# A change to a kernel

A Trainium2 kernel in raw Bass. Each change is traced through the code before it is run; then its result is given, and at the end why.

## The inputs

The reference program's inputs, by name, type and shape:

~~~text
x: float32 [3327, 128]
adj: float32 [3327, 3327]
L0_gnn_W: float32 [128, 256]
L1_gnn_W1: float32 [128, 128]
L1_gnn_b1: float32 [128]
L1_gnn_W2: float32 [128, 128]
L1_gnn_b2: float32 [128]
L1_gnn_W3: float32 [128, 128]
L1_gnn_b3: float32 [128]
L1_gnn_g1: float32 [128]
L1_gnn_be1: float32 [128]
L1_gnn_g2: float32 [128]
L1_gnn_be2: float32 [128]
L1_gnn_g3: float32 [128]
L1_gnn_be3: float32 [128]
L2_gnn_weight: float32 [128, 128]
L2_gnn_bias: float32 [128]
L3_gnn_gat_W: float32 [3, 128, 128]
L3_gnn_gat_a: float32 [3, 256, 1]
L3_gnn_edge_Wih: float32 [384, 128]
L3_gnn_edge_Whh: float32 [384, 128]
L3_gnn_edge_bih: float32 [384]
L3_gnn_edge_bhh: float32 [384]
L3_gnn_node_Wih: float32 [384, 128]
L3_gnn_node_Whh: float32 [384, 128]
L3_gnn_node_bih: float32 [384]
L3_gnn_node_bhh: float32 [384]
~~~

## The kernel

This version passes the check below. Parts that the changes do not touch are left out, as marked.

~~~python
from contextlib import ExitStack
import concourse.bass as bass
from concourse import mybir
ALU = mybir.AluOpType
ACT = mybir.ActivationFunctionType
F32 = mybir.dt.float32
BF16 = mybir.dt.bfloat16
I16 = mybir.dt.int16
AXX = mybir.AxisListType.X
N = 3327
P = 128
D = 128
T = -(-N // P)
W = 256
B = T * P // W
IT = W // P
HALF = T // 2
HEADS = 3
V = 2 * HEADS
# ... lines 20 to 27 left out
NMAX = float(STEP * (MSHIFT - 1))
TINY = 1e-30
# ... lines 30 to 36 stand in the diff
    def at(self, k, base=0):
        return self.r * (2 * k) + (base + k * self.c)
    def cols(self, k):
        return bass.ds(self.at(k), k)
def sweep(eng, step):
    step(Block(0), None)
    with eng.Fori(0, (B - 1) // 2) as r:
        step(Block(1, r), Block(0, r))
        step(Block(2, r), Block(1, r))
    step(None, Block(B - 1))
def sweep_three(eng, step, turn=lambda r: None):
    step(Block(0), None, None)
    step(Block(1), Block(0), None)
    with eng.Fori(0, (B - 3) // 2) as r:
        turn(r)
        step(Block(2, r), Block(1, r), Block(0, r))
        step(Block(3, r), Block(2, r), Block(1, r))
    turn(0)
    step(Block(B - 1), Block(B - 2), Block(B - 3))
    step(None, Block(B - 1), Block(B - 2))
    step(None, None, Block(B - 1))
def build(nc, adjt, diag, xrow, xcol, consts, rows, gru, gru_rows, ident, edge_gru, out):
    ctx = ExitStack()
    with ctx:
        def sb(name, shape, dt=F32):
            return ctx.enter_context(nc.sbuf_tensor(name, shape, dt))
        def sem(name):
            return ctx.enter_context(nc.semaphore(name))
        ring = sb("ring", [P, 2, T, W])
        X = sb("X", [P, T, D])
        res_eo = sb("res_eo", [P, T, D])
        xt_es = sb("xt_es", [P, T * D])
        FW = sb("FW", [P, 2, T * D])
        HW = sb("HW", [P, T, HEADS * D])
        region_m = sb("region_m", [P, T * W])
# ... lines 72 to 78 stand in the diff
        e_f = sb("e_f", [P, T, V])
        nbits = sb("nbits", [P, T, V])
# ... lines 81 to 85 left out
        gat_wt = cst[:, C_GWT:C_GWT + HEADS * D]
        gat_a = cst[:, C_GA:C_GA + V]
# ... lines 88 to 100 stand in the diff
        o += T * 9
        uneg = region_t[:, o:o + T * 9].bitcast(BF16).rearrange("p (t k) -> p t k", k=3 * V)
        assert o + T * 9 <= T * D
        mask5 = region_m[:, :].bitcast(BF16).rearrange("p (h s t c) -> p h s t c", h=2, s=2, t=HALF)
        mask6 = region_m[:, :].bitcast(I16).rearrange("p (k t c) -> p k t c", k=2, t=T)
# ... lines 106 to 112 stand in the diff
        def stg(k):
            return stage[:, k * W:(k + 1) * W]
        xs, zs, xTs, ys, gn, gt = (stg(k) for k in (0, 1, 2, 3, 6, 7))
        gates = stage[:, 4 * W:6 * W].rearrange("p (i c) -> p i c", i=IT)
# ... lines 117 to 120 left out
        def two(ap):
            return ap.rearrange("p (i f) -> p i f", i=IT)
        sd = small[:, 0:4].rearrange("p (i k) -> p i k", i=IT)
        rec = small[:, 4:6]
        drec = small[:, 6:8]
        bs = small[:, 8:20].rearrange("p (i k) -> p i k", i=IT)
        mv = small[:, 20:24].rearrange("p (i k) -> p i k", i=IT)
# ... lines 128 to 133 stand in the diff
        small_e = small[:, 33:45].rearrange("p (i v) -> p i v", i=IT)
        cell = small[:, 45:46]
        negsum = small[:, 48:48 + T]
        negtot, negall = small[:, 74:75], small[:, 75:76]
        flag = small[:, 76:77].bitcast(mybir.dt.int32)
        def ps(name, banks=1):
            return ctx.enter_context(nc.psum_tensor(name, [P, 512 * banks], F32))
        Z = [ps("Z0"), ps("Z1")]
        TP, HB, HC, ST = ps("TP"), ps("HB"), ps("HC"), ps("ST")
        E = ps("E", 2).rearrange("p (i c) -> p i c", i=IT)
        NUMB = [(Z[0], Z[1]), (E[:, 0, :], E[:, 1, :])]
# ... lines 145 to 155 stand in the diff
        s_dve = sem("dve_half_done")
# ... lines 157 to 159 left out
        s_a = sem("closing_a_done")
        s_var = sem("to_sqrt")
        s_std = sem("sqrt_done")
        s_d1 = sem("rows_ready")
        s_b = sem("rows_transposed")
        s_xt = sem("xTs_ready")
        s_cc = sem("closing_c_done")
        s_d2 = sem("operand_ready")
        s_u = sem("u_parts_ready")
# ... lines 169 to 181 stand in the diff
        s_flag = sem("flag_ready")
        s_eos = sem("edge_gru_stored")
# ... lines 184 to 188 left out
        s_nk = sem("negk_ready")
# ... lines 190 to 195 stand in the diff
        s_w2 = sem("neg_weights_ready")
# ... lines 197 to 201 left out
        s_es = sem("heads_summed")
# ... lines 203 to 210 left out
        def wait(eng, semaphore, value):
            if not (isinstance(value, int) and value <= 0):
                eng.wait_ge(semaphore, value)
        def alone(eng):
            eng.nop(nofuse=True)
# ... lines 216 to 219 left out
            def link(self, ins):
                ins.then_inc(self.sem, 1)
                self.done += 1
                self.eng.wait_ge(self.sem, self.turn + self.done)
            def sweep(self, step, per):
                step(Block(0), None)
                before = self.done
                with self.eng.Fori(0, (B - 1) // 2) as r:
                    self.turn = r * per
                    step(Block(1, r), Block(0, r))
                    step(Block(2, r), Block(1, r))
                self.turn = 0
                assert self.done - before == per, (self.done - before, per)
                self.done = before + per * ((B - 1) // 2)
                step(None, Block(B - 1))
            def sweep_three(self, step, per):
                def turn(r):
                    if isinstance(r, int):
                        self.turn = 0
                        assert self.done - self.before == per, (self.done - self.before, per)
                        self.done = self.before + per * ((B - 3) // 2)
                    else:
                        self.before = self.done
                        self.turn = r * per
                sweep_three(self.eng, step, turn)
        def slot(p, blk):
            return (p * B + blk.c) % 2
        def uses(p, blk, k=0):
            return blk.r * 16 + 16 * ((p * B + blk.c) // 2 + 1)
        def g(p, blk, k, more=0):
            return blk.at(k, k * p * B + more)
        block = ctx.enter_context(nc.Block())
        @block.sync
        def _(sp):
            sp.dma_start(cst, consts).then_inc(s_c, 16)
            sp.dma_start(FW[:, 0, :], xrow).then_inc(s_x, 16)
# ... lines 256 to 263 stand in the diff
                        sp.wait_ge(s_pe, pe_wait(h))
                    if dve_wait is not None:
                        alone(sp)
                        sp.wait_ge(*dve_wait(h))
                    src = adjt[bass.ds(blk.at(1), 1), :, h * HALF:(h + 1) * HALF, :]
# ... lines 269 to 272 left out
            for p in range(7):
# ... lines 274 to 281 left out
                for c in range(2):
# ... lines 283 to 286 left out
                    elif p == 5:
                        load(p, Block(c), pe_wait(Block(c)))
                    else:
                        load(p, Block(c), pe_wait(Block(c)),
                             {1: lambda h: (s_dve, 2 * B), 2: lambda h: (s_neg, 2 * B)}.get(p))
                with sp.Fori(0, (B - 3) // 2) as r:
                    load(p, Block(2, r), pe_wait(Block(2, r)), dve_wait(Block(2, r)))
                    load(p, Block(3, r), pe_wait(Block(3, r)), dve_wait(Block(3, r)))
                last = Block(B - 1)
                load(p, last, pe_wait(last), dve_wait(last))
# ... lines 297 to 304 stand in the diff
        @block.tensor
# ... lines 306 to 312 stand in the diff
            last.then_inc(s_wa, 1)
            pe.wait_ge(s_x, 32)
            def main(p, blk, t0, t1):
                zz_ = Z[slot(p, blk)][:, 0:W]
                for t in range(t0, t1):
                    if t in (0, HALF):
                        pe.wait_ge(arrived[slot(p, blk)][t // HALF], uses(p, blk))
                    f = X[:, t, :] if p == 5 else FW[:, p % 2, t * D:(t + 1) * D]
                    mm = pe.matmul(zz_, f, ring[:, slot(p, blk), t, :], start=t == 0, stop=t == T - 1)
                    if t in (HALF - 1, T - 1):
                        mm.then_inc(s_pe, 1)
            def step_a(p, blk):
                pe.wait_ge(s_zs, g(p, blk, 1, 1))
                if p == 0:
                    pe.wait_ge(s_dve, blk.at(2, 2))
                    for i in range(IT):
# ... lines 329 to 336 stand in the diff
                    for i in range(IT):
                        last = pe.transpose(two(tp)[:, i, :], zs[:, i * P:(i + 1) * P], idn[:, :])
                    last.then_inc(s_a, 1)
            def step_b(p, blk):
                pe.wait_ge(s_d1, g(p, blk, 1, 1))
                for i in range(IT):
                    last = pe.transpose(two(hb)[:, i, :], xs[:, i * P:(i + 1) * P], idn[:, :])
                last.then_inc(s_b, 1)
            def step_c(p, blk):
                if p == 3:
                    wgt = cst[:, C_W4:C_W4 + D]
                elif p < 3:
                    wgt = cst[:, C_W1 + p * D:C_W1 + (p + 1) * D]
                pe.wait_ge(s_xt, g(p, blk, 1, 1))
                for i in range(IT):
                    lhs = xTs[:, i * P:(i + 1) * P]
                    if p == 4:
# ... lines 354 to 405 stand in the diff
                if h == 0:
                    wait(pe, s_e5, blk.at(1))
                for t in range(HALF):
                    for i in range(IT):
                        for s, u in ((0, upos), (1, uneg)):
                            first = h == 0 and t == 0 and i == 0 and s == 0
# ... lines 412 to 416 left out
            def step5(mb, eb):
# ... lines 418 to 421 left out
                if mb:
                    logits(mb, 0)
                    if mb.c:
                        main(5, mb, HALF, T)
# ... lines 426 to 450 stand in the diff
                                     HW[:, half * HALF + t, h * D:(h + 1) * D], weight[:, buf, t, :],
                                     start=first and h % 2 == 0 and t == 0,
                                     stop=half == 1 and t == HALF - 1, skip_group_check=True)
                return last
            def step6(_, wb, sb_):
                for c in range(V):
                    half, h = divmod(c, HEADS)
# ... lines 458 to 464 stand in the diff
                                for n in range(HEADS):
                                    k = wb.at(V, half * HEADS + n + 1)
                                    products(wb, half, HEADS + n, 0, (s_tm2, k), (s_w2, k), False)\
                                        .then_inc(s_c2, 1)
                    if sb_ and c == 1:
                        pe.wait_ge(s_ev, sb_.at(1, 1))
                        alone(pe)
                        pe.wait_ge(s_es, sb_.at(1, 1))
                        for n in range(HEADS):
                            for i in range(IT):
                                last = pe.transpose(two(hsum[n])[:, i, :], heads_t[:, n, i * P:(i + 1) * P],
                                                    idn[:, :])
                        last.then_inc(s_tr, 1)
# ... lines 478 to 486 stand in the diff
                        last = pe.transpose(two(tp)[:, i, :], ys[:, i * P:(i + 1) * P], idn[:, :])
# ... lines 488 to 501 stand in the diff
            def copy_z(p, blk):
# ... lines 503 to 505 left out
                act.activation(zs, Z[slot(p, blk)][:, 0:W], ACT.Copy).then_inc(s_zs, 1)
            def copy_xt(p, blk):
                act.wait_ge(s_b, g(p, blk, 1, 1))
                act.activation(xTs, hb, ACT.Copy).then_inc(s_xt, 1)
            for p in range(5):
# ... lines 511 to 517 left out
                def step(mb, eb):
                    if p == 1 and mb:
                        negatives(mb, 0)
                        if not eb:
                            negatives(mb, 1)
                    if not eb:
                        return
                    copy_z(p, eb)
                    if p == 0:
                        act.wait_ge(s_var, eb.at(2, 1))
                        act.activation(std[:, 0:4], small[:, 0:4], ACT.Sqrt).then_inc(s_std, 1)
                    for k in range(1 if p == 0 else 0, VAR[p]):
                        act.wait_ge(s_var, eb.at(VAR[p], vbase[p] + k + 1))
                        act.activation(std[:, 0:2], mv[:, :, 1], ACT.Sqrt, bias=eps).then_inc(s_std, 1)
                    copy_xt(p, eb)
                    if p == 1 and mb:
                        negatives(mb, 1)
                sweep(act, step)
            def gate_functions(n, E):
# ... lines 537 to 543 stand in the diff
                if not eb:
                    return
                act.wait_ge(s_cc, g(5, eb, 1))
                act.activation(xs, X[:, eb.cols(IT), :].rearrange("p i f -> p (i f)"), ACT.Copy)\
                    .then_inc(s_d1, 1)
                copy_z(5, eb)
                copy_xt(5, eb)
                gate_functions(lambda k: eb.at(1, k), E)
# ... lines 552 to 561 stand in the diff
                    last = act.activation(pow_i[:, buf, t, :], negk[:, v % HEADS, :], ACT.Relu,
                                          bias=nbits[:, tt, v:v + 1])
                return last
            def step6(xb, wb, sb_):
                for c in range(V):
                    half, h = divmod(c, HEADS)
# ... lines 568 to 577 stand in the diff
                        alone(act)
                        if c < 2:
# ... lines 580 to 585 stand in the diff
                                                  scale=nneg[:, tt, h:h + 1])
                        last.then_inc(s_cd, 1)
                    if wb and c % HEADS == HEADS - 1:
                        with act.If(any_negative):
                            act.wait_ge(s_c6, wb.at(V, c + 1))
                            for n in range(HEADS):
                                powers(half, HEADS + n, 0).then_inc(s_t2, 1)
                                act.wait_ge(s_c2, wb.at(V, half * HEADS + n + 1))
                            alone(act)
                    if sb_ and c == 1:
                        act.wait_ge(s_c6, sb_.at(V, V))
                        bank = NUMB[sb_.c % 2]
                        act.activation(stage[:, 5 * W:7 * W], bank[0][:, 0:2 * W], ACT.Copy)
# ... lines 599 to 638 stand in the diff
                    pool.wait_ge(s_mx, blk.at(HEADS, h + 1))
                    alone(pool)
# ... lines 641 to 644 left out
                    pool.tensor_scalar(negk[:, h, :], negk[:, h, :], -128.0 * STEP, 128.0 * (STEP * MSHIFT + 127),
                                       ALU.mult, ALU.add).then_inc(s_nk, 1)
            sweep_three(pool, spread)
        @block.vector
        def _(dve):
            q = Links(dve, s_q)
            link = q.link
            dve.memset(ones[:, :], 1.0).then_inc(s_init, 1)
            dve.memset(eps, EPS).then_inc(s_init, 1)
# ... lines 654 to 661 stand in the diff
                for i in range(IT):
# ... lines 663 to 676 left out
            def rows(buf, blk):
                return buf[:, blk.cols(IT), :]
            def f_rows(p, blk):
# ... lines 680 to 691 stand in the diff
                dve.wait_ge(s_a, blk.at(1, 1))
                link(dve.tensor_tensor(sd[:, :, 0:1], E[:, :, 3 * D:3 * D + 1],
# ... lines 694 to 756 left out
            def operand(p, blk):
                dve.wait_ge(s_cc, g(p, blk, 1, 1))
                if p == 4:
                    alone(dve)
                    dve.tensor_copy(rows(HW, blk), E[:, :, 0:3 * D])
                    alone(dve)
                    dve.tensor_copy(rows(uraw, blk), E[:, :, 3 * D:3 * D + V]).then_inc(s_d2, 1)
                    return
                if p == 0:
                    alone(dve)
                    dve.tensor_copy(rows(res_eo, blk), two(hc))
                for i in range(IT):
                    st = dve.tensor_scalar(FW[:, (p + 1) % 2, bass.ds(blk.at(W, i * D), D)], two(hc)[:, i, :],
                                           norm[:, bass.ds(blk.at(IT, i), 1), 1 if p == 3 else 0], None, ALU.mult)
                st.then_inc(s_d2, 1)
# ... lines 772 to 784 stand in the diff
                    dve.wait_ge(s_na, 1)
                    dve.tensor_scalar(flag, negall, 0.0, None, ALU.is_gt).then_inc(s_flag, 1)
            dve.wait_ge(s_d2, 5 * B)
            tmp = region_m[:, 0:T * V].rearrange("p (t v) -> p t v", v=V)
            def three_parts(src, parts):
                for k in range(3):
                    link(dve.tensor_copy(parts(k), src))
                    if k < 2:
                        link(dve.tensor_tensor(src, src, parts(k), ALU.subtract))
            dve.wait_ge(s_cc, 5 * B)
# ... lines 795 to 800 left out
            def masks5(blk, h):
                dve.wait_ge(arrived[slot(5, blk)][h], uses(5, blk))
                wait(dve, s_s5, blk.at(2, h - 1))
                src = ring[:, slot(5, blk), h * HALF:(h + 1) * HALF, :]
                dve.tensor_scalar(mask5[:, h, 0], src, 0.0, None, ALU.is_gt)
                dve.tensor_scalar(mask5[:, h, 1], src, 0.0, None, ALU.is_lt).then_inc(s_m5, 1)
            def read_logits(blk):
                dve.wait_ge(s_s5, blk.at(2, 2))
                link(dve.tensor_reduce(small_e, ST[:, 0:IT * 3 * V].rearrange("p (i k v) -> p i v k", i=IT, k=3),
# ... lines 810 to 826 stand in the diff
                if eb:
                    read_logits(eb)
# ... lines 829 to 836 stand in the diff
            link(dve.tensor_scalar(tmp, e_f[:, :, :], LOG2E, NMAX, ALU.mult, ALU.min))
# ... lines 838 to 841 left out
            dve.scalar_tensor_tensor(out=nbits[:, :, :], in0=tmp, scalar=-LN2_LO, in1=nbits[:, :, :],
                                     op0=ALU.mult, op1=ALU.add).then_inc(s_ex, 1)
            dve.wait_ge(s_f, 1)
# ... lines 845 to 849 left out
            link(dve.tensor_copy(tmp, e_f[:, :, :]))
# ... lines 851 to 862 stand in the diff
                dve.wait_ge(arrived[slot(6, blk)][half], uses(6, blk))
                tiles = slice(half * HALF, (half + 1) * HALF)
                dve.tensor_scalar(mask6[:, blk.c % 2, tiles, :], ring[:, slot(6, blk), tiles, :], 0.0, -1.0,
                                  ALU.is_gt, ALU.mult).then_inc(s_mk, 1)
# ... lines 867 to 890 left out
            def weigh(blk, c):
                half, h = divmod(c, HEADS)
                tiles = slice(half * HALF, (half + 1) * HALF)
                dve.wait_ge(s_t, blk.at(V, c + 1))
# ... lines 895 to 900 stand in the diff
                dve.wait_ge(arrived[slot(6, blk)][1], uses(6, blk))
# ... lines 902 to 952 left out
            def step6(xb, wb, sb_):
                for c in range(V):
# ... lines 955 to 967 left out
                    if wb and h == HEADS - 1:
# ... lines 969 to 971 left out
                        dve.wait_ge(s_dve, wb.at(2, 2 * B + half))
                        alone(dve)
# ... lines 974 to 985 stand in the diff
                    xi = X[:, bass.ds(blk.at(IT, i), 1), :].rearrange("p i f -> p (i f)")
# ... lines 987 to 1008 left out
def kernel(x, adj, L0_gnn_W, L1_gnn_W1, L1_gnn_b1, L1_gnn_W2, L1_gnn_b2, L1_gnn_W3, L1_gnn_b3,
# ... lines 1010 to 1016 left out
    def arr(a):
        return np.asarray(a)
# ... lines 1019 to 1033 left out
    consts = np.concatenate(
        [w0[:, :D].T, w0[:, D:].T, arr(L1_gnn_W1), arr(L1_gnn_W2), arr(L1_gnn_W3), arr(L2_gnn_weight),
         gw.transpose(1, 0, 2).reshape(D, -1), gw.transpose(2, 0, 1).reshape(D, -1),
# ... lines 1037 to 1053 stand in the diff
    nc = bacc.Bacc("TRN2", target_bir_lowering=False, num_devices=1)
    args = {k: nc.dram_tensor(k + "_dram", v.shape, F32, kind="ExternalInput").ap() for k, v in arrays.items()}
    out = nc.dram_tensor("out_dram", (NP_, D), F32, kind="ExternalOutput").ap()
    edge_gru = nc.dram_tensor("edge_gru_dram", (P, T, D), F32, kind="Internal").ap()
    build(nc, edge_gru=edge_gru, out=out, **args)
    r = run_bass_kernel_spmd(nc, [{k + "_dram": v for k, v in arrays.items()}], core_ids=[0])
    return r.results[0]["out_dram"][:N]
~~~

## The check

Each version is built for the chip and then run in the instruction-level simulator with its race detector on. The run must end, and the outputs must be finite and agree with the reference within bounds. A version can fail by a data race, a semaphore race, a deadlock, NaN or inf, wrong values, a read of memory that it has not written, or a refusal by the build. The simulator fills memory that was never written with NaN and refuses most reads of bytes that still belong to an earlier tile.

## Change 1, to the kernel above

~~~diff
--- before.py
+++ after.py
@@ -30,7 +30,9 @@
 C_WAB, C_W1, C_W4, C_GW, C_GWT, C_GA = 0, 256, 640, 768, 1152, 1536
 C_GB = C_GA + 6
 C_END = C_GB + 7 * D
-R_B, R_BIH, R_BHH, R_END = 0, 384, 768, 1152
+BK = 6
+R_B, R_GRU, R_END = 0, 3 * D, 3 * D + 4 * D
+RF = R_END // 2
 class Block:
     def __init__(self, c, r=0):
         self.c, self.r = c, r
@@ -72,7 +74,7 @@
         region_t = sb("region_t", [P, T * D])
         stage = sb("stage", [P, 2048])
         idn = sb("idn", [P, P])
-        ones = sb("ones", [P, P])
+        ones = sb("ones", [P, P], BF16)
         dg = sb("dg", [P, T])
         norm = sb("norm", [P, T, 2])
         small = sb("small", [P, 80])
@@ -88,13 +90,13 @@
         wa = region_m[:, C_END:C_END + V]
         def gb(k):
             return cst[:, C_GB + k * D:C_GB + (k + 1) * D]
-        brow = region_t[0:1, 0:R_END]
-        wih = region_t[:, R_END:R_END + 3 * D]
-        whh = region_t[:, R_END + 3 * D:R_END + 6 * D]
-        o = R_END + 6 * D
+        brow = region_t[0:BK, 0:RF].bitcast(BF16)
+        wih = region_t[:, RF:RF + 3 * D]
+        whh = region_t[:, RF + 3 * D:RF + 6 * D]
+        o = RF + 6 * D
         xts = region_t[:, o:o + W]
-        colsum = region_t[:, o + W:o + 3 * W].rearrange("p (h c) -> p h c", h=2)
-        o += 3 * W
+        colsum = region_t[:, o + W:o + 5 * W].rearrange("p (k h c) -> p k h c", k=2, h=2)
+        o += 5 * W
         uraw = region_t[:, o:o + T * V].rearrange("p (t v) -> p t v", v=V)
         o += T * V
         upos = region_t[:, o:o + T * 9].bitcast(BF16).rearrange("p (t k) -> p t k", k=3 * V)
@@ -106,7 +108,10 @@
         cand = res_eo[:, :, :].rearrange("p t f -> p (t f)").bitcast(I16)\
             .rearrange("p (k t c) -> p k t c", k=2, t=HALF)
         eo7 = region_m[:, 0:T * D].rearrange("p (t f) -> p t f", t=T)
-        dump = HW[:, :, :].rearrange("p t f -> p (t f)")[:, 0:HALF * W].rearrange("p (t c) -> p t c", t=HALF)
+        hw_flat = HW[:, :, :].rearrange("p t f -> p (t f)")
+        dump = hw_flat[:, 0:HALF * W].rearrange("p (t c) -> p t c", t=HALF)
+        split = hw_flat[0:BK, 0:3 + R_END]
+        split_p = hw_flat[0:BK, R_END + 8:R_END + 8 + RF].bitcast(BF16)
         pow_i = region_t[:, :].bitcast(I16).rearrange("p (k t c) -> p k t c", k=2, t=HALF)
         pow_b = region_t[:, :].bitcast(BF16).rearrange("p (k t c) -> p k t c", k=2, t=HALF)
         weight = FW[:, :, :].rearrange("p k (t c) -> p k t c", t=HALF)
@@ -128,6 +133,7 @@
         std = small[:, 24:28]
         rstd = small[:, 28:30]
         eps = small[:, 30:31]
+        one = small[:, 77:78]
         diag1 = small[:, 31:33]
         zz = small[:, 33:39].rearrange("p (i h) -> p i h", i=IT)
         rz = small[:, 39:45].rearrange("p (i h) -> p i h", i=IT)
@@ -145,11 +151,13 @@
         tp, hb, hc = (x[:, 0:W] for x in (TP, HB, HC))
         DEN = [ST, TP]
         hsum = [hb, HB[:, W:2 * W], hc]
-        GATE = [E, (Z[0], Z[1])]
+        E_TILES = [E[:, i, :] for i in range(IT)]
+        GATE = [E_TILES, Z]
         s_c = sem("constants_in")
         s_x = sem("x_in")
         s_g = sem("edge_weights_in")
         s_n = sem("node_weights_in")
+        s_nr = sem("node_rows_split")
         arrived = [[sem(f"arrived_{s}{h}") for h in range(2)] for s in range(2)]
         s_init = sem("init_done")
         s_pe = sem("pe_half_done")
@@ -169,13 +177,14 @@
         s_m5 = sem("sign_masks_ready")
         s_s5 = sem("logits_half_done")
         s_e5 = sem("logits_read")
-        s_sig = sem("sigmoid_done")
+        s_sig = sem("gates_done")
         s_th = sem("to_tanh")
         s_tn = sem("tanh_done")
         s_go = sem("gru_done")
         s_ex = sem("to_exp")
         s_f = sem("exp_done")
         s_fp = sem("f_parts_ready")
+        s_hw = sem("hw_scaled")
         s_neg = sem("negatives_summed")
         s_nt = sem("negatives_total")
         s_na = sem("negatives_reduced")
@@ -190,6 +199,7 @@
         s_t = sem("powers_ready")
         s_tm = sem("powers_masked")
         s_w = sem("weights_ready")
+        s_z6 = sem("powers_multiplied")
         s_c6 = sem("chunk_done")
         s_t2 = sem("neg_powers_ready")
         s_tm2 = sem("neg_powers_masked")
@@ -256,8 +266,8 @@
             sp.dma_start(xt_es[:, :], xcol).then_inc(s_x, 16)
             sp.dma_start(dg[:, :], diag).then_inc(s_c, 16)
             sp.dma_start(idn[:, :], ident).then_inc(s_c, 16)
-            sp.dma_start(brow, rows).then_inc(s_c, 16)
-            sp.dma_start(region_t[:, R_END:R_END + 6 * D], gru[0]).then_inc(s_g, 16)
+            sp.dma_start(split, rows).then_inc(s_c, 16)
+            sp.dma_start(region_t[:, RF:RF + 6 * D], gru[0]).then_inc(s_g, 16)
             def load(p, blk, pe_wait=None, dve_wait=None):
                 for h in range(2):
                     if pe_wait is not None:
@@ -297,8 +307,8 @@
             sp.wait_ge(s_es, B + 1)
             sp.wait_ge(s_eos, 16)
             sp.dma_start(eo7, edge_gru).then_inc(s_n, 16)
-            sp.dma_start(region_t[0:1, 0:6 * D], gru_rows).then_inc(s_n, 16)
-            sp.dma_start(region_t[:, R_END:R_END + 6 * D], gru[1]).then_inc(s_n, 16)
+            sp.dma_start(split[:, 0:3 + 4 * D], gru_rows).then_inc(s_n, 16)
+            sp.dma_start(region_t[:, RF:RF + 6 * D], gru[1]).then_inc(s_n, 16)
             sp.wait_ge(s_fin, 1)
             sp.dma_start(out.rearrange("(t p) f -> p t f", p=P), res_eo[:, :, :]).then_inc(s_out, 16)
             sp.wait_ge(s_out, 16)
@@ -306,7 +316,7 @@
         def _(pe):
             pe.wait_ge(s_c, 64)
             pe.wait_ge(s_g, 16)
-            pe.wait_ge(s_init, 4)
+            pe.wait_ge(s_init, 5)
             for h in range(HEADS):
                 last = pe.matmul(ST[:, 2 * h:2 * h + 2], gat_wt[:, h * D:(h + 1) * D],
                                  gat_a[:, 2 * h:2 * h + 2], start=True, stop=True)
@@ -329,8 +339,8 @@
                         s = slice(i * P, (i + 1) * P)
                         pe.matmul(E[:, i, 0:2 * D], xts[:, s], wab, start=True, stop=True)
                         pe.matmul(E[:, i, 2 * D:3 * D], zs[:, s], wab[:, D:2 * D], start=True, stop=True)
-                        pe.matmul(E[:, i, 3 * D:3 * D + 1], colsum[:, 0, s], ones[:, 0:1], start=True, stop=False)
-                        last = pe.matmul(E[:, i, 3 * D:3 * D + 1], colsum[:, 1, s], ones[:, 0:1],
+                        pe.matmul(E[:, i, 3 * D:3 * D + 1], colsum[:, blk.c % 2, 0, s], one, start=True, stop=False)
+                        last = pe.matmul(E[:, i, 3 * D:3 * D + 1], colsum[:, blk.c % 2, 1, s], one,
                                          start=False, stop=True)
                     last.then_inc(s_a, 1)
                 else:
@@ -354,52 +364,54 @@
                         pe.matmul(E[:, i, 0:3 * D], lhs, gat_w, start=True, stop=True)
                         last = pe.matmul(E[:, i, 3 * D:3 * D + V], lhs, wa, start=True, stop=True)
                     else:
-                        last = pe.matmul(two(hc)[:, i, :], lhs, wgt, start=i == 0, stop=p == 3,
+                        if p < 3:
+                            pe.matmul(two(hc)[:, i, :], ones[0:BK, :], brow[:, R_B + p * D:R_B + (p + 1) * D],
+                                      start=i == 0, stop=False, skip_group_check=True)
+                        last = pe.matmul(two(hc)[:, i, :], lhs, wgt, start=p == 3 and i == 0, stop=True,
                                          skip_group_check=True)
-                        if p < 3:
-                            last = pe.matmul(two(hc)[:, i, :], ones[0:1, :],
-                                             brow[:, R_B + p * D:R_B + (p + 1) * D],
-                                             start=False, stop=True, skip_group_check=True)
                 last.then_inc(s_cc, 1)
             pe.wait_ge(s_was, 1)
-            def step(p, mb, eb):
-                main(p, mb, 0, 9)
+            def step(p, mb, eb, cb):
+                main(p, mb, 0, 3)
+                if eb:
+                    step_a(p, eb)
+                if cb:
+                    step_c(p, cb)
+                main(p, mb, 3, 23)
+                if eb:
+                    step_b(p, eb)
+                main(p, mb, 23, T)
+            def seam(p):
+                mb, eb, cb = Block(0), Block(B - 1), Block(B - 2)
+                pe.wait_ge(s_d2, p * B + B - 2)
+                main(p + 1, mb, 0, 3)
                 step_a(p, eb)
-                main(p, mb, 9, 18)
+                step_c(p, cb)
+                main(p + 1, mb, 3, T - 2 * IT)
                 step_b(p, eb)
-                main(p, mb, 18, T)
-                step_c(p, eb)
-            def seam(p):
-                mb, eb = Block(0), Block(B - 1)
                 pe.wait_ge(s_d2, p * B + B - 1)
-                main(p + 1, mb, 0, 9)
-                step_a(p, eb)
-                main(p + 1, mb, 9, 18)
-                step_b(p, eb)
-                main(p + 1, mb, 18, T - IT)
+                main(p + 1, mb, T - 2 * IT, T - IT)
                 step_c(p, eb)
                 pe.wait_ge(s_d2, (p + 1) * B)
                 main(p + 1, mb, T - IT, T)
             main(0, Block(0), 0, T)
             for p in range(5):
-                with pe.Fori(0, (B - 1) // 2) as r:
-                    step(p, Block(1, r), Block(0, r))
-                    step(p, Block(2, r), Block(1, r))
+                step(p, Block(1), Block(0), None)
+                with pe.Fori(0, (B - 3) // 2) as r:
+                    step(p, Block(2, r), Block(1, r), Block(0, r))
+                    step(p, Block(3, r), Block(2, r), Block(1, r))
+                step(p, Block(B - 1), Block(B - 2), Block(B - 3))
                 seam(p)
-            def gru_products(bias, E):
+            def gru_products(E):
                 for i in range(IT):
                     s = slice(i * P, (i + 1) * P)
-                    pe.matmul(E[i][:, 0:3 * D], zs[:, s], wih, start=True, stop=False, skip_group_check=True)
-                    pe.matmul(E[i][:, 0:2 * D], xTs[:, s], whh[:, 0:2 * D], start=False, stop=False,
+                    pe.matmul(E[i][:, 0:4 * D], ones[0:BK, :], brow[:, R_GRU:R_GRU + 4 * D], start=True, stop=False,
                               skip_group_check=True)
-                    pe.matmul(E[i][:, 3 * D:4 * D], xTs[:, s], whh[:, 2 * D:3 * D], start=False, stop=False,
+                    pe.matmul(E[i][:, 0:3 * D], zs[:, s], wih, start=False, stop=False, skip_group_check=True)
+                    pe.matmul(E[i][:, 0:2 * D], xTs[:, s], whh[:, 0:2 * D], start=False, stop=True,
                               skip_group_check=True)
-                    pe.matmul(E[i][:, 0:3 * D], ones[0:1, :], bias[:, 0:3 * D], start=False, stop=False,
-                              skip_group_check=True)
-                    pe.matmul(E[i][:, 0:2 * D], ones[0:1, :], bias[:, 3 * D:5 * D], start=False, stop=True,
-                              skip_group_check=True)
-                    last = pe.matmul(E[i][:, 3 * D:4 * D], ones[0:1, :], bias[:, 5 * D:6 * D],
-                                     start=False, stop=True, skip_group_check=True)
+                    last = pe.matmul(E[i][:, 3 * D:4 * D], xTs[:, s], whh[:, 2 * D:3 * D], start=False, stop=True,
+                                     skip_group_check=True)
                 last.then_inc(s_cc, 1)
             def logits(blk, h):
                 pe.wait_ge(s_m5, blk.at(2, h + 1))
@@ -426,25 +438,28 @@
                 if eb:
                     pe.wait_ge(s_zs, g(5, eb, 1, 1))
                     pe.wait_ge(s_xt, g(5, eb, 1, 1))
-                    gru_products(brow[:, R_BIH:R_END], [E[:, i, :] for i in range(IT)])
+                    gru_products(E_TILES)
                 if mb:
                     logits(mb, 1)
             pe.wait_ge(s_u, 1)
             sweep(pe, step5)
             pe.wait_ge(s_fp, 1)
+            pe.wait_ge(s_hw, HEADS)
             pe.wait_ge(s_zs, 6 * B)
             pe.wait_ge(s_flag, 1)
             any_negative = pe.value_load(flag[0:1, 0:1], min_val=0, max_val=1)
-            def products(blk, half, v, buf, masked, weighed, first):
+            def products(blk, half, v, buf, masked, weighed, first, powers_used=None):
                 par, h = blk.c % 2, v % HEADS
                 pe.wait_ge(*masked)
                 for t in range(HALF):
                     for i in range(IT):
                         k = i * 9 + h * 3
-                        pe.matmul(DEN[par][:, k:k + 3], pow_b[:, buf, t, i * P:(i + 1) * P],
+                        last = pe.matmul(DEN[par][:, k:k + 3], pow_b[:, buf, t, i * P:(i + 1) * P],
                                   fpart[:, half * HALF + t, v, :],
                                   start=first and h == 0 and t == 0 and i == 0,
                                   stop=half == 1 and t == HALF - 1, skip_group_check=True)
+                if powers_used is not None:
+                    last.then_inc(powers_used, 1)
                 pe.wait_ge(*weighed)
                 for t in range(HALF):
                     last = pe.matmul(NUMB[par][h // 2][:, h % 2 * W:(h % 2 + 1) * W],
@@ -458,7 +473,7 @@
                     if wb:
                         if c == 0:
                             wait(pe, s_es, wb.at(1) if wb.c else 0)
-                        products(wb, half, h, c % 2, (s_tm, wb.at(V, c + 1)), (s_w, wb.at(V, c + 1)), half == 0)\
+                        products(wb, half, h, c % 2, (s_tm, wb.at(V, c + 1)), (s_w, wb.at(V, c + 1)), half == 0, s_z6)\
                             .then_inc(s_c6, 1)
                         if c % HEADS == HEADS - 1:
                             with pe.If(any_negative):
@@ -478,9 +493,10 @@
             sweep_three(pe, step6)
             pe.wait_ge(s_n, 48)
             pe.wait_ge(s_es, B + 1)
-            def step7(mb, eb):
-                if mb:
-                    pe.wait_ge(s_d1, g(6, mb, 1, 1))
+            pe.wait_ge(s_nr, 1)
+            def step7(xb, mb, _):
+                if xb:
+                    pe.wait_ge(s_d1, g(6, xb, 1, 1))
                     for i in range(IT):
                         pe.transpose(two(hb)[:, i, :], xs[:, i * P:(i + 1) * P], idn[:, :])
                     for i in range(IT):
@@ -488,14 +504,12 @@
                     last.then_inc(s_b, 1)
                 if mb:
                     pe.wait_ge(s_xt, g(6, mb, 1, 1))
-                    gate = GATE[mb.c % 2]
-                    gru_products(region_t[0:1, 0:6 * D],
-                                 [gate[:, i, :] for i in range(IT)] if mb.c % 2 == 0 else list(gate))
-            sweep(pe, step7)
+                    gru_products(GATE[mb.c % 2])
+            sweep_three(pe, step7)
         @block.scalar
         def _(act):
             act.wait_ge(s_x, 32)
-            act.wait_ge(s_init, 4)
+            act.wait_ge(s_init, 5)
             act.wait_ge(s_wa, 1)
             act.activation(wa.rearrange("p (k h) -> p h k", k=2),
                            ST[:, 0:V].rearrange("p (h k) -> p h k", k=2), ACT.Copy).then_inc(s_was, 1)
@@ -537,7 +551,7 @@
                 act.wait_ge(s_cc, n(1 + 5 * B))
                 alone(act)
                 act.wait_ge(s_go, n(1))
-                act.activation(gates[:, :, :], E[:, :, 0:2 * D], ACT.Sigmoid).then_inc(s_sig, 1)
+                act.activation(gates[:, :, :], E[:, :, 0:2 * D], ACT.Tanh, scale=0.5).then_inc(s_sig, 1)
                 act.wait_ge(s_th, n(1))
                 act.activation(gn, gt, ACT.Tanh).then_inc(s_tn, 1)
             def step5(mb, eb):
@@ -552,10 +566,11 @@
             sweep(act, step5)
             act.wait_ge(s_ex, 1)
             act.activation(e_f[:, :, :], nbits[:, :, :], ACT.Exp).then_inc(s_f, 1)
+            act.wait_ge(s_go, B + 1)
+            act.dma_start(edge_gru, res_eo[:, :, :]).then_inc(s_eos, 16)
             act.wait_ge(s_flag, 1)
             any_negative = act.value_load(flag[0:1, 0:1], min_val=0, max_val=1)
             act.wait_ge(s_fp, 1)
-            act.wait_ge(s_eos, 16)
             def powers(half, v, buf):
                 for t in range(HALF):
                     tt = half * HALF + t
@@ -568,10 +583,11 @@
                     if wb:
                         if half == 0:
                             act.wait_ge(s_nk, wb.at(HEADS, h + 1))
-                        if c < 2:
-                            wait(act, s_c6, wb.at(V, c - 1) if wb.c else 0)
-                        else:
-                            act.wait_ge(s_c6, wb.at(V, c - 1))
+                        if wb.c or c >= 2:
+                            alone(act)
+                            act.wait_ge(s_z6, wb.at(V, c - 1))
+                            alone(act)
+                            act.wait_ge(s_w, wb.at(V, c - 1))
                         powers(half, h, c % 2).then_inc(s_t, 1)
                     if xb and c in ACT_CHUNKS:
                         act.wait_ge(s_mk, xb.at(2, half + 1))
@@ -580,6 +596,8 @@
                             wait(act, s_tree, xb.at(V, c - 1) if xb.c else 0)
                         else:
                             act.wait_ge(s_tree, xb.at(V, c - 1))
+                        if not xb.c:
+                            act.wait_ge(s_eos, 16)
                         for t in range(HALF):
                             tt = half * HALF + t
                             last = act.activation(cand[:, c % 2, t, :], mask6[:, xb.c % 2, tt, :], ACT.Copy,
@@ -599,40 +617,46 @@
                         act.activation(stage[:, 7 * W:8 * W], bank[1][:, 0:W], ACT.Copy).then_inc(s_ev, 1)
             sweep_three(act, step6)
             act.wait_ge(s_es, B + 1)
-            def step7(mb, eb):
-                if mb:
-                    if mb.c:
-                        act.wait_ge(s_b, g(6, mb, 1))
-                    act.activation(xs, X[:, mb.cols(IT), :].rearrange("p i f -> p (i f)"), ACT.Copy)
-                    act.activation(ys, xt_es[:, mb.cols(W)], ACT.Copy).then_inc(s_d1, 1)
+            def step7(xb, mb, eb):
+                if xb:
+                    if xb.c:
+                        act.wait_ge(s_b, g(6, xb, 1))
+                    act.activation(xs, X[:, xb.cols(IT), :].rearrange("p i f -> p (i f)"), ACT.Copy)
+                    act.activation(ys, xt_es[:, xb.cols(W)], ACT.Copy).then_inc(s_d1, 1)
                 if eb:
-                    gate = E if eb.c % 2 == 0 else None
-                    act.wait_ge(s_cc, g(6, eb, 1, 1))
-                    alone(act)
                     act.wait_ge(s_go, eb.at(1, B + 1))
                     for i in range(IT):
-                        last = act.activation(gates[:, i, :], (gate[:, i, :] if gate is not None else
-                                                               GATE[1][i])[:, 0:2 * D], ACT.Sigmoid)
+                        last = act.activation(gates[:, i, :], GATE[eb.c % 2][i][:, 0:2 * D], ACT.Tanh, scale=0.5)
                     last.then_inc(s_sig, 1)
+                    act.wait_ge(s_th, eb.at(1, B + 1))
+                    act.activation(gn, gt, ACT.Tanh).then_inc(s_tn, 1)
                 if mb:
-                    act.wait_ge(s_b, g(6, mb, 1, 1))
+                    act.wait_ge(s_cc, g(6, mb, 1, 1))
+                if xb:
+                    act.wait_ge(s_b, g(6, xb, 1, 1))
                     act.activation(zs, tp, ACT.Copy)
                     act.activation(xTs, hb, ACT.Copy).then_inc(s_xt, 1)
-                if eb:
-                    act.wait_ge(s_th, eb.at(1, B + 1))
-                    act.activation(gn, gt, ACT.Tanh).then_inc(s_tn, 1)
-            sweep(act, step7)
+            sweep_three(act, step7)
             act.wait_ge(s_var, vbase[5] + 1)
             act.activation(norm[:, :, 0], norm[:, :, 1], ACT.Sqrt, bias=eps).then_inc(s_std, 1)
         @block.gpsimd
         def _(pool):
             pool.wait_ge(s_nt, 1)
             pool.partition_all_reduce(negall, negtot, P, bass.bass_isa.ReduceOp.add).then_inc(s_na, 1)
-            pool.wait_ge(s_go, B + 1)
-            pool.dma_start(edge_gru, res_eo[:, :, :]).then_inc(s_eos, 16)
+            pool.wait_ge(s_f, 1)
+            pool.wait_ge(s_d2, 5 * B)
+            for h in range(HEADS):
+                hw = HW[:, :, h * D:(h + 1) * D]
+                pool.tensor_tensor(hw, hw, e_f[:, :, h:h + 1].broadcast_to([P, T, D]), ALU.mult).then_inc(s_hw, 1)
+            pool.wait_ge(s_flag, 1)
+            any_negative = pool.value_load(flag[0:1, 0:1], min_val=0, max_val=1)
             def spread(blk, _, __):
                 if not blk:
                     return
+                if blk.c:
+                    with pool.If(any_negative):
+                        pool.wait_ge(s_t2, blk.at(V))
+                        alone(pool)
                 for h in range(HEADS):
                     wait(pool, s_t, blk.at(V, h + 4 - V))
                     alone(pool)
@@ -654,8 +678,28 @@
             dve.memset(rec, 0.0).then_inc(s_go, 1)
             dve.memset(small[:, 31:48], 0.0).then_inc(s_init, 1)
             dve.memset(small[:, 48:80], 0.0).then_inc(s_es, 1)
-            dve.memset(colsum, 0.0).then_inc(s_init, 1)
+            dve.wait_ge(s_go, 1)
+            dve.wait_ge(s_es, 1)
+            dve.memset(one, 1.0).then_inc(s_init, 1)
             dve.wait_ge(s_c, 64)
+            def split_rows(n, dst, done):
+                r, part = split[:, 3:3 + n], split_p[:, 0:n]
+                for k in range(3):
+                    sel = split[:, k:k + 1]
+                    if k < 2:
+                        link(dve.tensor_copy(part, r))
+                        link(dve.tensor_tensor(r, r, part, ALU.subtract))
+                    src = part if k < 2 else r
+                    if k == 0:
+                        link(dve.tensor_scalar(dst, src, sel, None, ALU.mult))
+                    else:
+                        st = dve.scalar_tensor_tensor(out=dst, in0=src, scalar=sel, in1=dst,
+                                                      op0=ALU.mult, op1=ALU.add)
+                        if k < 2:
+                            link(st)
+                st.then_inc(done, 1)
+            split_rows(R_END, brow, s_init)
+            dve.wait_ge(s_init, 5)
             dve.wait_ge(s_x, 32)
             dve.wait_ge(s_was, 1)
             def layer_norm(y, dst, vwait):
@@ -680,12 +724,12 @@
                 return FW[:, p % 2, :].rearrange("p (t f) -> p t f", t=T)[:, blk.cols(IT), :]
             def col(ap, blk, i):
                 return ap[:, bass.ds(blk.at(IT, i), 1)]
-            def sums(blk):
-                for h in range(2):
+            def sums(blk, h):
+                if True:
                     dve.wait_ge(arrived[slot(0, blk)][h], uses(0, blk))
-                    if h == 0:
-                        wait(dve, s_a, blk.at(1))
-                    dve.tensor_reduce(colsum[:, h, :],
+                    if h == 0 and blk.c:
+                        wait(dve, s_a, blk.at(1, -1))
+                    dve.tensor_reduce(colsum[:, blk.c % 2, h, :],
                                       ring[:, slot(0, blk), h * HALF:(h + 1) * HALF, :]
                                       .rearrange("p t c -> p c t"), AXX, ALU.add).then_inc(s_dve, 1)
             def close0(blk):
@@ -772,13 +816,16 @@
             close = [close0, lambda b: close_l(1, b), lambda b: close_l(2, b), lambda b: close_l(3, b), close4]
             LINKS = [2 * 11, 2 * 8, 2 * 8, 2 * 12, 2 * 7]
             for p in range(5):
-                def step(mb, eb):
+                def step(mb, eb, cb):
                     if mb and p == 0:
-                        sums(mb)
+                        sums(mb, 0)
                     if eb:
                         close[p](eb)
-                        operand(p, eb)
-                q.sweep(step, LINKS[p])
+                    if cb:
+                        operand(p, cb)
+                    if mb and p == 0:
+                        sums(mb, 1)
+                q.sweep_three(step, LINKS[p])
                 if p == 1:
                     dve.wait_ge(s_neg, 2 * B)
                     dve.tensor_reduce(negtot, negsum, AXX, ALU.add).then_inc(s_nt, 1)
@@ -810,17 +857,20 @@
                                        AXX, ALU.add))
                 dve.scalar_tensor_tensor(out=rows(e_f, blk), in0=small_e, scalar=ALPHA, in1=small_e,
                                          op0=ALU.mult, op1=ALU.max).then_inc(s_e5, 1)
-            def gru_rows_(n, blk, E=E):
+            def gru_rows_(n, blk, E):
                 dve.wait_ge(s_sig, n(1))
                 for i in range(IT):
-                    st = dve.tensor_tensor(two(gt)[:, i, :], E[i][:, 3 * D:4 * D], gates[:, i, 0:D], ALU.mult)
+                    st = dve.scalar_tensor_tensor(out=two(gt)[:, i, :], in0=gates[:, i, 0:D], scalar=1.0,
+                                                  in1=E[i][:, 3 * D:4 * D], op0=ALU.add, op1=ALU.mult)
                 link(st)
                 for i in range(IT):
-                    st = dve.tensor_tensor(two(gt)[:, i, :], E[i][:, 2 * D:3 * D], two(gt)[:, i, :], ALU.add)
+                    st = dve.scalar_tensor_tensor(out=two(gt)[:, i, :], in0=two(gt)[:, i, :], scalar=0.5,
+                                                  in1=E[i][:, 2 * D:3 * D], op0=ALU.mult, op1=ALU.add)
                 st.then_inc(s_th, 1)
                 dve.wait_ge(s_tn, n(1))
                 link(dve.tensor_tensor(two(gt), rows(X, blk), two(gn), ALU.subtract))
-                link(dve.tensor_tensor(two(gt), two(gt), gates[:, :, D:2 * D], ALU.mult))
+                link(dve.scalar_tensor_tensor(out=two(gt), in0=gates[:, :, D:2 * D], scalar=1.0, in1=two(gt),
+                                              op0=ALU.add, op1=ALU.mult))
             def step5(mb, eb):
                 if mb:
                     masks5(mb, 0)
@@ -829,8 +879,9 @@
                 if mb:
                     masks5(mb, 1)
                 if eb:
-                    gru_rows_(lambda k: eb.at(1, k), eb, [E[:, i, :] for i in range(IT)])
-                    dve.tensor_tensor(rows(res_eo, eb), two(gt), two(gn), ALU.add).then_inc(s_go, 1)
+                    gru_rows_(lambda k: eb.at(1, k), eb, E_TILES)
+                    dve.scalar_tensor_tensor(out=rows(res_eo, eb), in0=two(gt), scalar=0.5, in1=two(gn),
+                                             op0=ALU.mult, op1=ALU.add).then_inc(s_go, 1)
             q.sweep(step5, 2 * 4)
             dve.wait_ge(s_e5, B)
             dve.wait_ge(s_s5, 2 * B)
@@ -851,12 +902,8 @@
             three_parts(tmp, lambda k: fpart[:, :, :, k])
             rpos = region_m[:, 512:512 + T * HEADS].rearrange("p (t h) -> p t h", h=HEADS)
             link(dve.reciprocal(rpos, e_f[:, :, 0:HEADS]))
-            for h in range(HEADS):
-                hw = HW[:, :, h * D:(h + 1) * D]
-                st = dve.tensor_tensor(hw, hw, e_f[:, :, h:h + 1].broadcast_to([P, T, D]), ALU.mult)
             dve.tensor_tensor(e_f[:, :, HEADS:V], e_f[:, :, HEADS:V], rpos, ALU.mult).then_inc(s_fp, 1)
             dve.wait_ge(s_fp, 1)
-            dve.wait_ge(s_go, B + 1)
             dve.wait_ge(s_eos, 16)
             any_negative = dve.value_load(flag[0:1, 0:1], min_val=0, max_val=1)
             def mask(blk, half):
@@ -895,6 +942,9 @@
                 dve.tensor_tensor(pow_i[:, c % 2], pow_i[:, c % 2], mask6[:, blk.c % 2, tiles, :],
                                   ALU.bitwise_and).then_inc(s_tm, 1)
                 dve.wait_ge(s_tm, blk.at(V, c + 1))
+                if blk.c or c >= 2:
+                    alone(dve)
+                    dve.wait_ge(s_c6, blk.at(V, c - 1))
                 dve.tensor_tensor(weight[:, c % 2], ring[:, slot(6, blk), tiles, :], pow_b[:, c % 2], ALU.mult)\
                     .then_inc(s_w, 1)
             def neg_maxima(blk):
@@ -974,12 +1024,13 @@
                         dve.memset(cell, 0.0).then_inc(s_dve, 1)
             q.sweep_three(step6, 2 * (V * 3 + V - len(ACT_CHUNKS) + 5))
             dve.wait_ge(s_n, 48)
+            split_rows(4 * D, brow[:, R_GRU:R_GRU + 4 * D], s_nr)
             def step7(_, blk):
                 if not blk:
                     return
-                gru_rows_(lambda k: blk.at(1, B + k), blk,
-                          [E[:, i, :] for i in range(IT)] if blk.c % 2 == 0 else GATE[1])
-                dve.tensor_tensor(two(gt), two(gt), two(gn), ALU.add).then_inc(s_go, 1)
+                gru_rows_(lambda k: blk.at(1, B + k), blk, GATE[blk.c % 2])
+                dve.scalar_tensor_tensor(out=two(gt), in0=two(gt), scalar=0.5, in1=two(gn),
+                                         op0=ALU.mult, op1=ALU.add).then_inc(s_go, 1)
                 dve.wait_ge(s_go, g(1, blk, 1, 2))
                 link(dve.tensor_tensor(two(gt), two(gt), rows(eo7, blk), ALU.add))
                 for i in range(IT):
@@ -1037,17 +1088,22 @@
          a.transpose(2, 0, 1).reshape(D, V)]
         + [wide(v) for v in (L1_gnn_g1, L1_gnn_be1, L1_gnn_g2, L1_gnn_be2, L1_gnn_g3, L1_gnn_be3, L2_gnn_bias)],
         axis=1)
-    rows = np.concatenate([arr(v) for v in (L1_gnn_b1, L1_gnn_b2, L1_gnn_b3, L3_gnn_edge_bih, L3_gnn_edge_bhh)])
+    none = np.zeros(D, np.float32)
+    def bias_rows(plain, bih, bhh):
+        bih, bhh = arr(bih), arr(bhh)
+        pair = [plain + [bih, none], [none] * len(plain) + [bhh[:2 * D], none, bhh[2 * D:]]]
+        return np.stack([np.concatenate([np.eye(3, dtype=np.float32)[k // 2], *pair[k % 2]]) for k in range(BK)])
+    rows = bias_rows([arr(v) for v in (L1_gnn_b1, L1_gnn_b2, L1_gnn_b3)], L3_gnn_edge_bih, L3_gnn_edge_bhh)
     arrays = {
         "adjt": off.reshape(T, P, B, W).transpose(2, 1, 0, 3),
         "diag": dgn.reshape(T, P).T,
         "xrow": xp.reshape(T, P, D).transpose(1, 0, 2).reshape(P, T * D),
         "xcol": xp.T,
         "consts": consts,
-        "rows": rows[None],
+        "rows": rows,
         "gru": np.stack([np.concatenate([arr(i).T, arr(h).T], axis=1) for i, h in
                          ((L3_gnn_edge_Wih, L3_gnn_edge_Whh), (L3_gnn_node_Wih, L3_gnn_node_Whh))]),
-        "gru_rows": np.concatenate([arr(L3_gnn_node_bih), arr(L3_gnn_node_bhh)])[None],
+        "gru_rows": bias_rows([], L3_gnn_node_bih, L3_gnn_node_bhh),
         "ident": np.eye(P, dtype=np.float32),
     }
     arrays = {k: np.ascontiguousarray(v) for k, v in arrays.items()}
~~~

### Trace

1. The hunks, in order.
 - Constants: `BK = 6`, `R_END = 896`, `RF = 448`.
 - Buffers: `ones` becomes bf16. `brow` becomes six bf16 rows in `region_t`. `colsum` gets two slots. `split` and `split_p` alias `HW`. `one` is `small[:, 77:78]`.
 - Semaphores: `s_nr`, `s_hw` and `s_z6` are new, and `s_init` reaches 5.
 - SP: the row loads go to `split`.
 - PE, passes 0 to 4: `step_c` moves one step later (`cb`), and `seam` is rewritten. The bias products come first, in bf16.
 - PE, later: `products` signals `s_z6`, and step 7 has three stages.
 - ACT: sigmoid becomes tanh, the edge store moves here, and waits use `s_z6`.
 - Pool: it scales `HW`.
 - DVE: `split_rows` is added. `sums` is split in two, and `operand(p, cb)` runs after `close[p](eb)`. The GRU algebra changes, and `weigh` gains a wait.
 - Host: `bias_rows`.

2. Sizes. T = 26, HALF = 13, B = 13, W = 256. In `region_t`, o = 448 + 768 = 1216, then 2496 after `xts` and `colsum`, 2652 after `uraw`, 2886 after `upos` and 3120 after `uneg`. The assert against 3328 holds. `split` ends at 899 and `split_p` starts at 904, so they do not overlap.

3. Does the bias splitting give the right rows? `split_rows` stores the high part times selector 0, then adds the middle and the low part. The selectors are `np.eye(3)[k // 2]`, so row pairs 0-1, 2-3 and 4-5 hold one part each. A product with `ones[0:BK, :]` sums all of them. The `bhh` row is `[r, z, 0, n]`, which matches columns 0:2D and 3D:4D. All dependent instructions are linked except the last, which signals `done`. Correct.

4. Initial counts. `ones`, `eps`, `small[:, 31:48]`, `one` and the split make five increments of `s_init`. `one` lies inside `small[:, 48:80]`, and `dve.wait_ge(s_es, 1)` orders its 1.0 after that zero fill. `flag` is column 76, so it does not overlap. The lost zero fill of `colsum` matters little, since both halves are reduced before `step_a`, which waits `s_dve` at `blk.at(2, 2)`.

5. Is a `colsum` slot overwritten early? Block 2 reuses slot 0 and waits `s_a >= 1`, which is `step_a` of block 0. Block 1 has threshold 0 and needs no wait. Block 3 waits 2. Closed by `wait(dve, s_a, blk.at(1, -1))`.

6. Progress of the skewed passes. For middle block k+1, PE runs `step_a(k+1)`, `step_c(k)`, then `step_b(k+1)`. DVE runs `close(k+1)`, then `operand(k)`. `close(k+1)` needs `s_a(k+1)` and ACT's square roots, and `operand(k)` needs `s_cc(k)`, already issued. In `seam`, `s_d2 >= p*B + 11` needs operands 0 to 10, whose products were issued in the step before. The wait for 12 needs `close(12)` and `operand(11)`, for which `step_a(12)` and `step_c(11)` stand on PE before that wait. No cycle appears. The link total per two-step trip is unchanged, since `operand` has no links.

7. `xTs` and `hb`. `copy_xt(k+1)` waits `s_b(k+1)`, and `step_b(k+1)` follows `step_c(k)` on PE, so `xTs` is free. `step_c(k)` waits `s_xt(k)` before `step_b(k+1)` writes `hb`. Both single buffers are ordered; the Trainium skill's PSUM page states that matmuls start and complete in program order.

8. `hc` is also single. Who protects `operand(k-1)`, reading `two(hc)`, from `step_c(k)`, writing it? Before the change DVE ran `close(k-1)`, `operand(k-1)`, `close(k)`, so `s_d1(k)` implied that the read was over. Now `close(k)` comes first, its rows release `step_b(k)`, and `operand(k-1)` is issued afterwards. The chain `s_d1(k)` to `s_b(k)` to `s_xt(k)` to `step_c(k)` therefore contains no completion of `operand(k-1)`.

9. Other edges into `step_c(k)`. Take p = 1 and k = 2, in the PE call with `mb = 4`, `eb = 3`, `cb = 2`.
 - `main` waits only `arrived`.
 - `step_a(3)` waits only `s_zs`, because the `s_dve` wait stands under `if p == 0`.
 - `step_c(2)` waits only `s_xt >= 13 + 3`.
 - None names `s_d2`, which `operand(1)` raises to 15.
 - On ACT, `copy_xt(2)` and the `s_var` waits of block 2 depend on `close(2)`, ahead of `operand(1)`. Block 3's square roots come after `copy_z(3)` has raised `s_zs`.
 - The left-out start of `copy_z` is not seen. A wait there for operand progress as far as block 2 would be circular, and one for block 1 is not shown.

10. Does pass 0 have the fault too? `step_a(3)` waits `s_dve >= 8`, which includes `sums(3, 1)`. DVE runs that after `operand(1)`, so pass 0 is covered. The `seam` is covered as well: `s_d2 >= p*B + 11` precedes `step_c(11)`, and `p*B + 12` precedes `step_c(12)`. The gap is in the steps of passes 1 to 4, for k = 1 to 10.

11. Pass 4 has the same gap at `E`. `operand(4, k-1)` copies `E[:, :, 0:3 * D]` and the logits columns, while `step_c(4, k)` writes both `E` banks with `start=True`. Again only `s_xt(k)` is awaited. The Trainium skill's PSUM page says that the hardware does not arbitrate a TensorE write against a VectorE read of one bank and quadrant. In usual timing the DVE read begins soon after `s_d1` while PE still has several products to do, so the values may survive, but no wait establishes that order.

12. The GRU algebra. sigmoid(a) = (1 + tanh(a/2))/2. The candidate is `(t+1)*h_n*0.5 + x_n`, and the result is `(t+1)*(h-n)*0.5 + n`. Both are exact rewrites.

13. Step 7. In step n, ACT serves block n-2's gates before it releases `s_xt(n-1)`... correction of the index: the `s_xt` raised in step n is for block n, and `gru_products(n)` runs on PE one step later. That product reuses the banks of block n-2, whose last DVE read raised `s_th(n-2)`, awaited by ACT before that `s_xt`. `zs` is rewritten only after `s_cc` of `mb`. Ordered.

14. Step 6. Chunk c waits `s_z6` and `s_w` at `wb.at(V, c - 1)`, which covers chunk c-2 of the same buffer. The weight buffer waits `s_c6` at the same count. On Pool the `HW` scaling waits `s_f` and `s_d2 = 5B`, and PE waits `s_hw = 3`. From `s_f` through step 6, DVE rewrites only `e_f[:, :, HEADS:V]`, disjoint from the columns Pool reads. The ACT store waits `s_go`, and the first `cand` write waits `s_eos`.

15. Weighing. Numbers, counts and aliases hold in the printed lines. The skew lost one edge: `step_c(k)` no longer follows `operand(k-1)` in passes 1 to 4, first on `hc` with p = 1. It is unordered on every schedule, whether or not the accesses overlap in time. The forecast is a data race in PSUM between PE and DVE; the remaining doubt is an ordering in the left-out `copy_z` or loads.

Verdict before the run: it fails with a data race (chance of passing: 24 in 100).

### Result

The version failed with a data race.

~~~text
PsumBankConflict: PSUM bank conflict (core 0): PE WRITE(HC) and the earlier DVE READ(HC) both use PSUM bank 4, partitions 0-31, and nothing orders them: the earlier instruction is DVE instruction #357 and engine PE is only synchronized with DVE instructions through #355.
Prior Instruction I-7537 : DVE TensorScalarPtr out=[dt.float32@FW_set:R[DVE_tmp_7535][[6656, 128], [1, 128]]] in=[dt.float32@HC_set+128:[[512, 128], [1, 128]], dt.float32@norm_set:R[DVE_tmp_7544][[52, 128], [2, 1]]] op0=AluOpType.mult reverse0=False op1=AluOpType.bypass reverse1=False apply_transpose=False is_tensor_scalar_addr=False is_scalar_tensor_tensor=False is_tensor_tensor_scan=False negate_second_output=False  update:S[operand_ready]++1
Current Instruction I-954 :  PE Matmult wait:S[xTs_ready]>=R[PE_tmp_903] out=[dt.float32@HC_set:[[512, 128], [1, 128]]] in=[dt.bfloat16@region_t_set+128:[[6656, 6], [1, 128]], dt.bfloat16@ones_set:[[128, 6], [1, 128]]] start_tensor_calc=True stop_tensor_calc=False tile_size=(32, 128) tile_position=(0, 0) 
~~~

## Trying a fix

Steps 8 and 9 found this fault. `I-7537` is an `operand` of pass 1 reading `HC` and raising `operand_ready`. `I-954` is the next block's bias product in `step_c`, at `brow` offset 128 (p = 1), behind only `xTs_ready`. A wait on `s_d2` in `step_c` also covers `E` in pass 4.

~~~diff
--- before.py
+++ after.py
@@ -358,4 +358,5 @@
                 elif p < 3:
                     wgt = cst[:, C_W1 + p * D:C_W1 + (p + 1) * D]
+                wait(pe, s_d2, g(p, blk, 1))
                 pe.wait_ge(s_xt, g(p, blk, 1, 1))
                 for i in range(IT):
~~~

Block k of pass p now waits for p*B + k operands, so the last read of `hc` or `E` precedes its products. Operand k needs this block's `s_cc`, so no uncounted increment can outrun the wait. Operand k-1 needs `close` of block k, whose `step_a` and `step_b` are already issued, so no cycle appears. Block 0 of pass 0 skips the wait. The remaining risk is a second fault in the rewritten later passes or an ordering in left-out lines. Chance of passing: 83 in 100.

The patched version passed the check.

The pass confirms that the wait on `s_d2` supplies the lost order without a deadlock; the patched version was not run on a chip. It cures the fault and keeps the skew. It gives up only the chance that `step_c` starts before that read ends. In pass 0 and in `seam` the order already stood. Contrary to the text before the run, block 0 of pass 0 does not skip the wait: its `step_c` is called in the loop as `Block(0, r)`, so the value is no Python integer, and the wait is emitted with a count of 0 on the first trip, where it holds at once. Mending under `if cb:` in `step` would serve as well. No run tested pass 4's `E` alone.

## Why change 1 failed

The rule comes from the message and from the Trainium skill's PSUM page: same-bank, same-quadrant accesses of TensorE and VectorE must be ordered, since colliding reads return wrong data. In the kernel before the change, DVE ran `operand(k-1)` before `close(k)`, so `s_xt(k)` implied that the read was over. A chip is exposed to harm: nothing in the code stops the write from coming first or overlapping. Not run on one.

The trace in hindsight. Step 8 decided it, and steps 9 and 10 then excluded `s_d2`, pass 0 and the seam. Their values recount: 13 + 3 = 16 for `s_xt`, 13 + 2 = 15 for `s_d2`, and 2·3 + 2 = 8 for `s_dve`.

Step 9 left open the unseen start of `copy_z`; the message settles that no such wait supplied the order for the reported pair. The gap of step 11, on `E` in pass 4, is closed in the patched version too, because the new wait stands ahead of the branch on `p == 4`. Step 11's remark on usual timing is a guess, not run.

To carry over. When a software pipeline moves the reader of a single buffer behind the next block's closing step, check whether the next write to that buffer is still ordered after that read, by a wait of its own or through a chain, pass by pass, since one pass may be covered by another semaphore.
